# A change to a kernel

A Trainium2 kernel in raw Bass. Each change is traced through the code before it is run; then its result is given, and at the end why.

## The inputs

The reference program's inputs, by name, type and shape:

~~~text
x: float32 [2, 1024, 256]
ctx_512: float32 [2, 77, 128]
g_xattn: float32 [2]
g_ffn: float32 [2]
L0_xattn_Wq: float32 [256, 256]
L0_xattn_bq: float32 [256]
L0_xattn_Wk: float32 [128, 256]
L0_xattn_bk: float32 [256]
L0_xattn_Wv: float32 [128, 256]
L0_xattn_bv: float32 [256]
L0_ffn_w1: float32 [256, 1024]
L0_ffn_b1: float32 [1024]
L0_ffn_w2: float32 [1024, 256]
L0_ffn_b2: float32 [256]
L1_xattn_Wq: float32 [256, 256]
L1_xattn_bq: float32 [256]
L1_xattn_Wk: float32 [128, 256]
L1_xattn_bk: float32 [256]
L1_xattn_Wv: float32 [128, 256]
L1_xattn_bv: float32 [256]
L1_xattn_Wo: float32 [256, 256]
L1_xattn_bo: float32 [256]
L1_ffn_wg: float32 [256, 8]
L1_ffn_w1: float32 [8, 256, 1024]
L1_ffn_b1: float32 [8, 1024]
L1_ffn_w2: float32 [8, 1024, 256]
L1_ffn_b2: float32 [8, 256]
~~~

## The kernel

This version passes the check below. Parts that the changes do not touch are left out, as marked.

~~~python
from contextlib import ExitStack
import concourse.bass as bass
from concourse import mybir
F32 = mybir.dt.float32
F32R = mybir.dt.float32r
BF16 = mybir.dt.bfloat16
I32 = mybir.dt.int32
U32 = mybir.dt.uint32
ALU = mybir.AluOpType
ACT = mybir.ActivationFunctionType
AX_X = mybir.AxisListType.X
P = 128
GRID8 = 1.5 * 2.0 ** 15
GRID0 = 1.5 * 2.0 ** 23
STEP = 0.25
STEP_UNITS = 64
LN_EPS = 1e-5
GATE_EPS = 1e-9
ORDER = [0, 1, 2, 3, 5, 6, 7, 8, 4, 9]
ROUNDS = ([(0, c) for c in range(4)] + [(1, c) for c in range(4)]
          + [(2, 0), (2, 1), (2, 2), (3, 0), (2, 3), (3, 1), (3, 2), (3, 3), (3, 4)])
PIECES = [(0, 4), (4, 4), (8, 4), (12, 3), (15, 1)]
KEYS_SPLIT_AFTER = [1, 2, 4, 6]
LAG = 3
def bcast(ap, shape):
    return ap.to_broadcast(shape)
def flamingo_gated_two_layers(nc, x, ctx_512, g_xattn, g_ffn,
                              Wq0, bq0, Wk0, bk0, Wv0, bv0, w1_0, b1_0, w2_0, b2_0,
                              Wq1, bq1, Wk1, bk1, Wv1, bv1, Wo1, bo1, wg, w1, b1, w2, b2, out):
    B, S, D = x.shape
    KEYS, CD = ctx_512.shape[1:]
    FF = w1_0.shape[1]
    NE = wg.shape[1]
    TOK = B * S
    NT = TOK // P
    NC = NT // 4
    KD = D // P
    PAIRS = FF // (2 * P)
    HEADS, HD = 16, D // 16
    HH = HEADS // KD
    HK = HH * KEYS
    KJ = -(-HK // P)
    CAP = 2 * TOK // NE
    SLOT_TILES = NE * CAP // P
    KP = KEYS + 1
    NB_PAIRS = NC * PAIRS
    RING = 2 * PAIRS
    NS = 8
# ... lines 49 to 52 left out
    normed_rows = nc.dram_tensor("normed_rows", [TOK, D], F32).ap()
    normed_tiles = normed_rows.rearrange("(t p) d -> p t d", p=P)
    with ExitStack() as ctx:
        def sb(name, shape, dt=F32):
            return ctx.enter_context(nc.sbuf_tensor(name, shape, dt))
        def sem(name):
            return ctx.enter_context(nc.semaphore(name))
# ... lines 60 to 79 left out
        NBR = 8 + 8 * NE + 8
        biasT = sb("biasT", [P, NBR])
        ident = sb("ident", [P, P])
# ... lines 83 to 97 left out
        PS = ctx.enter_context(nc.psum_tensor("PS", [P, 8, 512], F32))
        B1_0, B1, BK0, BQ0, BQ1, BK1 = 0, 8, 8 + 8 * NE, 10 + 8 * NE, 12 + 8 * NE, 14 + 8 * NE
        def view(a, *shape):
            n = 1
            for s in shape:
                n *= s
            v = tmp[:, a:a + n]
            names = " ".join(f"d{i}" for i in range(len(shape)))
            if len(shape) == 1:
                return v
            return v.rearrange(f"p ({names}) -> p {names}", **{f"d{i}": s for i, s in enumerate(shape)})
        at = [0]
        def take(*shape):
            n = 1
            for s in shape:
                n *= s
            v = view(at[0], *shape)
            at[0] += n
            return v
# ... lines 117 to 147 left out
        hB = view(6144, 2, 2, 512)
        eC = view(0, 2, HEADS, KEYS)
        eT = view(2464, 2 * KJ, P)
        qT = view(5024, KD, 512)
        conc = view(6048, 2, D)
        concT = view(6560, 2, KD, P)
        yC = view(7072, 2, D)
        recC = view(7616, 2, HEADS)
        lgT = view(7648, 512)
        Kblk = kv[:, :].rearrange("p (a b n) -> p a b n", a=2, b=2)
        hT_hi_flat = hT_hi[:, :, :, :].rearrange("p a b n -> p (a b n)")
        hT_lo_flat = hT_lo[:, :, :, :].rearrange("p a b n -> p (a b n)")
        K_hi, K_lo = hT_hi_flat[:, 0:4 * HK], hT_lo_flat[:, 0:4 * HK]
        def part_of_keys(i):
            return Kblk[:, i % 2, i // 2, :], slice(i * HK, (i + 1) * HK)
        q_hi, q_lo = [a[:, 3072:3072 + KD * 512].rearrange("p (k n) -> p k n", k=KD)
                      for a in (hT_hi_flat, hT_lo_flat)]
        r_at = [3744]
        def small_take(*shape):
            n = 1
            for d in shape:
                n *= d
            v = view(r_at[0], *shape)
            r_at[0] += n
            return v
        logits = small_take(NT, NE)
        top = small_take(NT, NE)
# ... lines 175 to 200 left out
        sel_gate = view(2048, 1536).bitcast(BF16).rearrange("p (q a n) -> p q a n", q=32, a=3)
        onehotA = view(1024, 32, 32)
        b2e_bc = kv[:, 0:NE * D].rearrange("p (e d) -> p e d", e=NE)
        tg_unit = small[:, 19:20]
        pick_row = w_hi[:, 5, :, :, :].rearrange("p a b c -> p (a b c)").rearrange("p (r n) -> p r n", n=P)
        bias_hl, bias_hi = w_hi[:, 6, 0, 0, 0:P], w_hi[:, 6, 0, 1, 0:P]
        gD = view(0, 2, 2, 512)
        yD = view(2048, 2, 4, D)
        tD = view(4096, 4, D)
        T = PS[:, 0:2, :]
        H = PS[:, 2:6, :].rearrange("p (s f) n -> p s f n", s=2)
        O = PS[:, 6:8, :].rearrange("p b (t d) -> p (b t) d", d=D)
        ST = PS[0:KP, 2, :]
        SA = PS[:, 3, 0:4 * KEYS].rearrange("p (t n) -> p t n", t=4)
        ATA = PS[:, 2, :]
        SC = PS[:, 2:5, :]
        AT0, AT1, PV = PS[:, 5, :], PS[:, 6, :], PS[:, 7, 0:2 * (P + HH)]
        LG = PS[:, 1, 0:4 * NE].rearrange("p (t e) -> p t e", t=4)
        def score_pieces():
            return [(0, 0, 6 * KEYS, 0, 0), (0, 6 * KEYS, HK, 1, 0),
                    (1, 0, 4 * KEYS, 1, 2 * KEYS), (1, 4 * KEYS, HK, 2, 0)]
        x_loaded = [sem(f"x_loaded{c}") for c in range(NC)]
        first_loaded = sem("first_loaded")
        setup_loaded = sem("setup_loaded")
        late_loaded = sem("late_loaded")
        raw_loaded = [sem(f"raw_loaded{s}") for s in range(2)]
        consts_made = sem("consts_made")
        pool_chain = sem("pool_chain")
        dve_chain = sem("dve_chain")
        act_chain = sem("act_chain")
        setup_psum = sem("setup_psum")
        setup_sbuf = sem("setup_sbuf")
        keys_placed = sem("keys_placed")
        late_split = sem("late_split")
        tanh_ready = sem("tanh_ready")
        w_hi_ready = sem("w_hi_ready")
        w_lo_ready = sem("w_lo_ready")
        var_ready = sem("var_ready")
        rstd_ready = sem("rstd_ready")
# ... lines 240 to 260 left out
        grid_ready = sem("grid_ready")
# ... lines 262 to 274 left out
        klo_ready = sem("klo_ready")
        c_scores = sem("c_scores")
        c_shift = sem("c_shift")
        c_exp = sem("c_exp")
# ... lines 279 to 310 left out
        def round_of(stage, c):
            return ROUNDS.index((stage, c))
        NR = len(ROUNDS)
        def tiles_of(r):
            if r >= NR:
                return 0, 4
            stage, c = ROUNDS[r]
            return PIECES[c] if stage == 3 else (4 * c, 4)
        def saves_before(r):
            return sum(1 for q in range(r % 2, r, 2) if ROUNDS[q][0] == 3)
        def x_ready(eng, stage, c):
            if stage == 0:
                eng.wait_ge(x_loaded[c], 16)
            elif stage == 1:
                eng.wait_ge(x1_ready, 4 * (c + 1))
            elif stage == 2:
                eng.wait_ge(x2_ready, c + 1)
            else:
                eng.wait_ge(x3_ready, PIECES[c][0] + PIECES[c][1])
        def round_used(eng, r):
            s, c = ROUNDS[r] if r < NR else (4, 0)
            if s == 0:
                eng.wait_ge(a_columns, c + 1)
            elif s == 1:
                eng.wait_ge(hid_ready, PAIRS * (c + 1))
            elif s == 2:
                eng.wait_ge(q_ready, c + 1)
            elif s == 3:
                eng.wait_ge(lgT_ready, c + 1)
            else:
                eng.wait_ge(hid_ready, NB_PAIRS + PAIRS * (r - NR + 1))
        block = ctx.enter_context(nc.Block())
        N_FIRST, N_LATER = 9, 11
        @block.sync
        def _(sp):
            def first(dst, src):
                sp.dma_start(dst, src).then_inc(first_loaded, 16)
            def later(dst, src):
                sp.dma_start(dst, src).then_inc(setup_loaded, 16)
            def load_x(c):
                sp.dma_start(xr[:, 4 * c:4 * c + 4, :], xf[:, 4 * c:4 * c + 4, :]).then_inc(x_loaded[c], 16)
            load_x(0)
            first(ctx_sb[0:KEYS, :, :], ctx_512.rearrange("b k d -> k b d"))
# ... lines 354 to 373 left out
            for dst, src in ((wo[:, :, :], Wo1.rearrange("(k p) e -> p k e", p=P)),
                             (b2_bc[:, :], b2_0.partition_broadcast(P)), (bo_bc[:, :], bo1.partition_broadcast(P))):
                sp.dma_start(dst, src).then_inc(late_loaded, 16)
            def load_unit(u):
                p = u % PAIRS
                a, b = (w1_0, w2_0) if u < PAIRS else (w1[u // PAIRS - 1], w2[u // PAIRS - 1])
                if u >= 2:
                    sp.wait_ge(w_hi_ready, u - 1)
                    sp.wait_ge(w_lo_ready, u - 1)
                dst = w_raw[:, u % 2, :, :, :]
                sp.dma_start(dst[:, 0, :, :],
                             a.rearrange("(k p) f -> p k f", p=P)[:, :, 256 * p:256 * p + 256]
                             ).then_inc(raw_loaded[u % 2], 16)
                sp.dma_start(dst[:, 1, :, :],
                             b[256 * p:256 * p + 256, :].rearrange("(f p) d -> p f d", p=P)
                             ).then_inc(raw_loaded[u % 2], 16)
            def save(d):
                r = round_of(3, d)
                i, n = tiles_of(r)
                sp.wait_ge(x3_ready, i + n)
                sp.dma_start(out_tiles[:, i:i + n, :], xr[:, i:i + n, :]).then_inc(out_init, 16)
                sp.wait_ge(xn_ready, r + 1)
                sp.dma_start(normed_tiles[:, i:i + n, :], xn[:, r % 2, 0:n, :]).then_inc(xn_saved[r % 2], 16)
            for u in range(2 * PAIRS + 1):
                load_unit(u)
            save(0)
            load_unit(2 * PAIRS + 1)
            load_unit(2 * PAIRS + 2)
            save(1)
            load_unit(2 * PAIRS + 3)
            save(2)
            sp.wait_ge(c_scores, 2 * NT)
            sp.dma_start(b2e_bc, b2.rearrange("e d -> (e d)").partition_broadcast(P)
                         .rearrange("p (e d) -> p e d", e=NE)).then_inc(b2e_loaded, 16)
            save(3)
            save(4)
            for u in range(3 * PAIRS, (NE + 1) * PAIRS):
                load_unit(u)
        @block.gpsimd
        def _(pool):
            def link(ins, n=[0]):
                n[0] += 1
                ins.then_inc(pool_chain, 1)
                pool.wait_ge(pool_chain, n[0])
            pool.memset(minus_half[:, :], -0.5).then_inc(consts_made, 1)
            link(pool.memset(ident[:, :], 0.0))
            pool.affine_select(out=ident[:, :], in_=ident[:, :], compare_op=ALU.not_equal, fill=1.0,
                               base=0, pattern=[[-1, P]], channel_multiplier=1).then_inc(consts_made, 1)
            link(pool.memset(headmask, 1.0))
            link(pool.affine_select(out=headmask, in_=headmask, compare_op=ALU.is_ge, fill=0.0,
# ... lines 424 to 437 left out
            def power(r):
                pool.wait_ge(var_ready, r + 1)
                n = tiles_of(r)[1]
                pool.tensor_tensor(rstd[:, r % NS, 0:n], ve[:, r % NS, 0:n], minus_half[:, 0:n],
                                   ALU.pow).then_inc(rstd_ready, 1)
            def low_parts(u):
                pool.wait_ge(w_hi_ready, u + 1)
                pool.tensor_tensor(w_lo[:, u % RING, :, :, :].rearrange("p a b c -> p (a b c)"),
                                   w_raw[:, u % 2, :, :, :].rearrange("p a b c -> p (a b c)"),
                                   w_hi[:, u % RING, :, :, :].rearrange("p a b c -> p (a b c)").bitcast(F32),
                                   ALU.subtract).then_inc(w_lo_ready, 1)
# ... lines 449 to 451 left out
            for m in range(KD):
                for b in range(2):
                    pool.tensor_tensor(Kblk[:, m, b, :].rearrange("p (h k) -> p h k", h=HH),
                                       bcast(KT1[:, m, b, :].unsqueeze(1), [P, HH, KEYS]),
                                       bcast(headmask.unsqueeze(2), [P, HH, KEYS]), ALU.mult).then_inc(keys_placed, 1)
# ... lines 457 to 461 left out
            def low_keys(i):
                pool.wait_ge(khi_ready, i + 1)
                whole, here = part_of_keys(i)
                pool.tensor_tensor(K_lo[:, here], whole, K_hi[:, here].bitcast(F32),
                                   ALU.subtract).then_inc(klo_ready, 1)
            pool.wait_ge(hT_used, NB_PAIRS)
            pool.wait_ge(x2_ready, NC)
            flag = dict(allow_small_or_imprecise_dtypes=True)
            pool.iota(iota_e, pattern=[[1, NE]], base=0, channel_multiplier=0, **flag).then_inc(rt_consts, 1)
            pool.iota(iota_a, pattern=[[P, 32]], base=0, channel_multiplier=0, **flag).then_inc(rt_consts, 1)
# ... lines 472 to 495 left out
            def gather(e):
                if e == 0:
                    pool.wait_ge(idx_ready, 1)
                    for r in (NR, NR + 1):
                        pool.wait_ge(xn_saved[r % 2], 16 * saves_before(r))
                pool.wait_ge(tr_ready, NR + e - 1)
                for j in range(4):
                    a = 4 * e + j
                    pool.indirect_dma_start(xn[:, (NR + e) % 2, j, :], None, normed_rows,
                                            bass.IndirectOffsetOnAxis(ap=src_idx[:, a:a + 1].bitcast(U32), axis=0),
                                            bounds_check=TOK - 1, oob_is_err=False).then_inc(gathered[e % 2][j], 16)
            def scatter(e):
                if e == 0:
                    pool.wait_ge(out_init, 16 * len(PIECES))
                else:
                    pool.wait_ge(added, 64 * e)
                for j in range(4):
                    a = 4 * e + j
                    pool.wait_ge(y_ready, a + 1)
                    pool.indirect_dma_start(out_rows,
                                            bass.IndirectOffsetOnAxis(ap=dst_idx[:, a:a + 1].bitcast(U32), axis=0),
                                            yD[:, e % 2, j, :], None, bounds_check=TOK - 1, oob_is_err=False,
                                            compute_op=ALU.add).then_inc(added, 16)
# ... lines 519 to 526 left out
        def _(act):
            def link(ins, n=[0]):
                n[0] += 1
                ins.then_inc(act_chain, 1)
                act.wait_ge(act_chain, n[0])
            def x_hi(r):
                act.wait_ge(tr_ready, r + 1)
                if r >= 2:
                    round_used(act, r - 2)
                n = P * tiles_of(r)[1]
                act.activation(xT_hi[:, r % 2, :, 0:n], T[:, :, 0:n], ACT.Copy).then_inc(xhi_ready, 1)
            def high_parts(u):
                act.wait_ge(raw_loaded[u % 2], 32 * (u // 2 + 1))
                if u >= RING:
                    v = u - RING
                    last = NB_PAIRS if v < PAIRS else NB_PAIRS + v - PAIRS + 1
                    act.wait_ge(hT_used, last)
                if u == RING - 1:
                    act.wait_ge(a_scores, NC)
                act.activation(w_hi[:, u % RING, :, :, :].rearrange("p a b c -> p (a b c)"),
                               w_raw[:, u % 2, :, :, :].rearrange("p a b c -> p (a b c)"),
                               ACT.Copy).then_inc(w_hi_ready, 1)
# ... lines 549 to 568 left out
            def apply(r):
                act.wait_ge(shift_ready, 1 if r < 2 * NC else 2)
                act.wait_ge(tr_ready, r - 1)
                c = ROUNDS[r][1]
                if r >= NC + 3:
                    act.wait_ge(x2_ready, r - NC - 2)
                for i in range(4):
                    ins = act.activation(xn[:, r % 2, i, :], xr[:, 4 * c + i, :], ACT.Identity,
                                         bias=shift_by[:, r % 4, i:i + 1], scale=rstd[:, r % NS, i:i + 1])
                ins.then_inc(xn_ready, 1)
            def to_grid(g):
                act.wait_ge(hid_ready, g + 1)
                if g == 0:
                    act.wait_ge(late_split, 1)
                    act.wait_ge(keys_placed, 4)
                    act.wait_ge(val_copied, KJ)
                if g >= 2:
                    act.wait_ge(weighted, g - 1)
                act.activation(aB[:, g % 2, :, :], H[:, g % 2, :, :], ACT.Identity,
                               bias=small[:, 18:19]).then_inc(grid_ready, 1)
# ... lines 589 to 613 left out
            def copy_queries(c):
                act.wait_ge(q_ready, c + 1)
                for m in range(KD):
                    act.activation((qT if c == 0 else q_hi)[:, m, :], T[:, m, :], ACT.Identity,
                                   bias=biasT[:, BQ1 + m:BQ1 + m + 1]).then_inc(q_copied if c == 0 else qhi_ready, 1)
            def copy_logits(c):
                act.wait_ge(lgT_ready, c + 1)
                if c >= 1:
                    act.wait_ge(lg_ready, c)
                n = P * PIECES[c][1]
                act.activation(lgT[0:NE, 0:n], T[0:NE, 0, 0:n], ACT.Copy).then_inc(lgT_copied, 1)
            copy_queries(0)
            for t in range(NT + 2):
# ... lines 627 to 654 left out
                if t < NT:
# ... lines 656 to 659 left out
                    if t in KEYS_SPLIT_AFTER:
# ... lines 661 to 663 left out
                        whole, here = part_of_keys(i)
                        act.activation(K_hi[:, here], whole, ACT.Copy).then_inc(khi_ready, 1)
                    if t % 2 == 1:
                        high_parts(PAIRS + t // 2)
# ... lines 668 to 676 left out
            for G in range(NE * PAIRS):
# ... lines 678 to 681 left out
                for f in range(2):
                    col = B1 + 8 * e + 2 * p + f
                    act.activation(gD[:, G % 2, f, :], H[:, G % 2, f, :], ACT.Gelu,
                                   bias=biasT[:, col:col + 1]).then_inc(e_gelu, 1)
                if p == 2 and e + 1 < NE:
                    x_hi(NR + e + 1)
# ... lines 688 to 691 left out
        def _(dve):
            marks = [0]
            def mark(ins):
                marks[0] += 1
                ins.then_inc(dve_chain, 1)
                return marks[0]
            def link(ins):
                dve.wait_ge(dve_chain, mark(ins))
# ... lines 700 to 713 left out
            def apply(r):
                dve.wait_ge(rstd_ready, r + 1)
                if r >= 2:
                    dve.wait_ge(tr_ready, r - 1)
                if saves_before(r):
                    dve.wait_ge(xn_saved[r % 2], 16 * saves_before(r))
                first, n = tiles_of(r)
                for i in range(n):
                    ins = dve.tensor_scalar(xn[:, r % 2, i, :], xr[:, first + i, :],
                                            mv[:, r % NS, i, 0:1], rstd[:, r % NS, i:i + 1],
                                            ALU.subtract, ALU.mult)
                ins.then_inc(xn_ready, 1)
            def x_lo(r):
                dve.wait_ge(xhi_ready, r + 1)
                n = P * tiles_of(r)[1]
                dve.tensor_tensor(xT_lo[:, r % 2, :, 0:n], T[:, :, 0:n], xT_hi[:, r % 2, :, 0:n].bitcast(F32),
                                  ALU.subtract).then_inc(xlo_ready, 1)
# ... lines 731 to 755 left out
            def rest_of_setup():
                dve.tensor_copy(ctx_rep, bcast(ctxT.unsqueeze(2), [P, 2, HH, KEYS]))
                dve.wait_ge(setup_loaded, 16 * N_LATER)
                dve.wait_ge(setup_psum, 4)
                dve.tensor_tensor(V0[0:KEYS, :, :], PS[0:KEYS, 7, :].rearrange("p (b d) -> p b d", b=2),
                                  bcast(bv0_bc[0:KEYS, :].unsqueeze(1), [KEYS, 2, D]), ALU.add)
                for m in range(KD):
                    ins = dve.tensor_scalar(KT1[:, m, :, :], PS[:, 5, m * 2 * KEYS:(m + 1) * 2 * KEYS]
                                            .rearrange("p (b k) -> p b k", b=2),
                                            biasT[:, BK1 + m:BK1 + m + 1], None, ALU.add)
                ins.then_inc(setup_sbuf, 1)
# ... lines 767 to 779 left out
            for c in range(NC):
                dve.wait_ge(a_scores, c + 1)
                dve.tensor_reduce(nmaxA, SA, AX_X, ALU.max, negate=True).then_inc(a_max, 1)
                if c == 0:
                    rest_of_setup()
# ... lines 785 to 800 left out
                value_setup(c)
            dve.tensor_tensor(pick_row, bcast(ident[:, 0:8].unsqueeze(2), [P, 8, P]),
                              bcast(ident[:, 32:40].unsqueeze(2), [P, 8, P]), ALU.add)
            dve.tensor_copy(bias_hl[0:8, :], b1_rows[0:8, :])
            link(dve.tensor_copy(bias_hi[32:40, :], b1_rows[32:40, :]))
# ... lines 806 to 818 left out
            def shifts(r, n):
                dve.wait_ge(rstd_ready, r + n)
                here = slice(r % 4, r % 4 + n)
                at = slice(r % NS, r % NS + n)
                dve.scalar_tensor_tensor(out=shift_by[:, here, :], in0=mv[:, at, :, 0], scalar=-1.0,
                                         in1=rstd[:, at, :], op0=ALU.mult, op1=ALU.mult).then_inc(shift_ready, 1)
            shifts(NC + 1, 3)
            def segment(g):
                a, k = aB[:, g % 2, :, :], kB[:, g % 2, :, :]
                dve.wait_ge(grid_ready, g + 1)
                if g >= 2:
                    dve.wait_ge(quant_ready, g - 1)
                dve.tensor_scalar(k.bitcast(I32), a.bitcast(I32), -STEP_UNITS, None,
                                  ALU.bitwise_and).then_inc(knot_ready, 1)
                dve.wait_ge(knot_ready, g + 1)
                offset_at[g % 2] = mark(dve.tensor_scalar(a.bitcast(I32), a.bitcast(I32), STEP_UNITS - 1, None,
                                                          ALU.bitwise_and))
            offset_at = [0, 0]
            def interpolate(g):
                k = kB[:, g % 2, :, :]
                dve.wait_ge(gelu_ready, 2 * (g + 1))
                dve.tensor_tensor(k, k, g0B[:, g % 2, :, :], ALU.subtract).then_inc(rise_ready, 1)
                dve.wait_ge(dve_chain, offset_at[g % 2])
                dve.wait_ge(rise_ready, g + 1)
                dve.scalar_tensor_tensor(out=k, in0=k, scalar=256.0 / STEP_UNITS, in1=aB[:, g % 2, :, :].bitcast(I32),
                                         op0=ALU.mult, op1=ALU.mult).then_inc(weighted, 1)
            def quantise(g):
                dve.wait_ge(weighted, g + 1)
                if g >= 2:
                    dve.wait_ge(hlo_ready, g - 1)
                dve.scalar_tensor_tensor(out=hB[:, g % 2, :, :].bitcast(I32), in0=g0B[:, g % 2, :, :], scalar=256.0,
                                         in1=kB[:, g % 2, :, :], op0=ALU.mult, op1=ALU.add).then_inc(quant_ready, 1)
            def low_half(g):
                dve.wait_ge(hhi_ready, g + 1)
                if g >= 4:
                    dve.wait_ge(hT_used, g - 3)
                dve.scalar_tensor_tensor(out=hT_lo[:, g % 4, :, :], in0=hB[:, g % 2, :, :].bitcast(I32),
                                         scalar=2.0 ** -8, in1=hT_hi[:, g % 4, :, :].bitcast(F32),
                                         op0=ALU.mult, op1=ALU.subtract).then_inc(hlo_ready, 1)
            def ffn_output(c):
                dve.wait_ge(hT_used, PAIRS * (c + 1))
                dve.wait_ge(tr_ready, NC + c + 2)
                dve.scalar_tensor_tensor(out=xn[:, (c + 1) % 2, :, :].bitcast(I32), in0=O, scalar=256.0, in1=bcast(b2_bc[:, :].unsqueeze(1), [P, 4, D]),
                                         op0=ALU.mult, op1=ALU.add).then_inc(o_free, 1)
            def ffn_residual(c):
                dve.wait_ge(o_free, c + 1)
                dve.scalar_tensor_tensor(out=xr[:, 4 * c:4 * c + 4, :], in0=xn[:, (c + 1) % 2, :, :].bitcast(I32),
                                         scalar=tg_unit,
                                         in1=xr[:, 4 * c:4 * c + 4, :], op0=ALU.mult,
                                         op1=ALU.add).then_inc(x2_ready, 1)
            def shift(t):
                dve.wait_ge(c_scores, 2 * t + 1)
                if t >= 2:
                    dve.wait_ge(c_trA, 2 * (t - 1))
                    dve.wait_ge(c_trB, t - 1)
                big = SC[:, 0:2, 0:6 * KEYS].rearrange("p b (h k) -> p b h k", k=KEYS)
                rest = SC[:, 2, 0:4 * KEYS].rearrange("p (h k) -> p h k", k=KEYS)
                mx = nmaxC[:, t % 2, :]
                dve.tensor_reduce(mx[:, 0:12].rearrange("p (b h) -> p b h", b=2), big, AX_X, ALU.max, negate=True)
                dve.wait_ge(c_scores, 2 * t + 2)
                link(dve.tensor_reduce(mx[:, 12:16], rest, AX_X, ALU.max, negate=True))
                dve.tensor_tensor(eC[:, t % 2, 0:12, :].rearrange("p (b h) k -> p b h k", b=2), big,
                                  bcast(mx[:, 0:12].rearrange("p (b h) -> p b h", b=2).unsqueeze(3),
                                        [P, 2, 6, KEYS]), ALU.add).then_inc(c_shift, 1)
                dve.tensor_tensor(eC[:, t % 2, 12:16, :], rest, bcast(mx[:, 12:16].unsqueeze(2), [P, 4, KEYS]),
                                  ALU.add).then_inc(c_shift, 1)
            for g in range(NB_PAIRS + LAG):
                r = NC + g // PAIRS + 1
                if g < NB_PAIRS:
                    segment(g)
                    if g % PAIRS == 2:
                        x_lo(r)
                if 1 <= g <= NB_PAIRS:
                    interpolate(g - 1)
                    if g % PAIRS == 2 and g > PAIRS:
                        ffn_output(g // PAIRS - 1)
                        ffn_residual(g // PAIRS - 1)
                if 2 <= g <= NB_PAIRS + 1:
                    low_half(g - 2)
# ... lines 898 to 908 left out
            def normalise(s):
                dve.wait_ge(c_pv, s + 1)
                pv = PV.rearrange("p (m n) -> p m n", m=2)
                rc = recC[:, s % 2, :].rearrange("p (m h) -> p m h", m=2)
                if s >= 2:
                    dve.wait_ge(c_ctr, s - 1)
                link(dve.reciprocal(rc, pv[:, :, P:P + HH]))
                dve.tensor_tensor(conc[:, s % 2, :].rearrange("p (m h d) -> p m h d", m=2, h=HH),
                                  pv[:, :, 0:P].rearrange("p m (h d) -> p m h d", h=HH),
                                  bcast(rc.unsqueeze(3), [P, 2, HH, HD]), ALU.mult).then_inc(c_conc, 1)
            def low_queries(c):
                for m in range(KD):
                    dve.wait_ge(qhi_ready, KD * (c - 1) + m + 1)
                    dve.scalar_tensor_tensor(out=q_lo[:, m, :], in0=T[:, m, :], scalar=biasT[:, BQ1 + m:BQ1 + m + 1],
                                             in1=q_hi[:, m, :].bitcast(F32), op0=ALU.add,
                                             op1=ALU.subtract).then_inc(q_copied, 1)
            def heads_residual(s):
                dve.wait_ge(c_wo, s + 1)
                y = yC[:, s % 2, :]
                dve.tensor_tensor(y, AT1[:, 256:512], bo_bc[:, :], ALU.add).then_inc(c_wofree, 1)
                dve.wait_ge(c_wofree, s + 1)
                dve.scalar_tensor_tensor(out=xr[:, s, :], in0=y, scalar=tg[:, 1:2], in1=xr[:, s, :],
                                         op0=ALU.mult, op1=ALU.add).then_inc(x3_ready, 1)
            def take_logits(c):
                dve.wait_ge(lg_ready, c + 1)
                first, n = PIECES[c]
                dve.tensor_copy(logits[:, first:first + n, :], LG[:, 0:n, :]).then_inc(lg_copied, 1)
            def top_two(c):
                first, n = PIECES[c]
                here = slice(first, first + n)
                dve.wait_ge(lg_copied, c + 1)
                for t in range(first, first + n):
                    ins = dve.max(top[:, t, :], logits[:, t, :])
                link(ins)
                for t in range(first, first + n):
                    ins = dve.max_index(topi[:, t, :].bitcast(U32), top[:, t, :], logits[:, t, :])
                link(ins)
                link(dve.tensor_copy(ixf[:, :, here], topi[:, here, 0:2].bitcast(U32).rearrange("p t k -> p k t")))
                if c == 0:
                    dve.wait_ge(rt_consts, 6)
                for k in range(2):
                    ins = dve.tensor_tensor(mask_bf[:, :, k, here].rearrange("p e t -> p t e"),
                                            bcast(ixf[:, k, here].unsqueeze(2), [P, n, NE]),
                                            bcast(iota_e.unsqueeze(1), [P, n, NE]), ALU.is_equal)
# ... lines 953 to 1012 left out
            def rows_hot(part):
                q = 8 * part
                dve.tensor_tensor(onehotB[:, q:q + 8, :], bcast(bl[:, q:q + 8].unsqueeze(2), [P, 8, P]),
                                  bcast(iota_b.unsqueeze(1), [P, 8, P]), ALU.is_equal).then_inc(rt_hot, 1)
# ... lines 1017 to 1053 left out
            def split_hidden(G):
                k = NB_PAIRS + G
                dve.wait_ge(e_gelu, 2 * (G + 1))
                dve.wait_ge(hT_used, k - 3)
                dve.tensor_copy(hT_hi[:, k % 4, :, :], gD[:, G % 2, :, :]).then_inc(hhi_ready, 1)
                dve.wait_ge(hhi_ready, k + 1)
                dve.tensor_tensor(hT_lo[:, k % 4, :, :], gD[:, G % 2, :, :],
                                  hT_hi[:, k % 4, :, :].bitcast(F32), ALU.subtract).then_inc(hlo_ready, 1)
            def low_parts(u):
                dve.wait_ge(w_hi_ready, u + 1)
                dve.tensor_tensor(w_lo[:, u % RING, :, :, :].rearrange("p a b c -> p (a b c)"),
                                  w_raw[:, u % 2, :, :, :].rearrange("p a b c -> p (a b c)"),
                                  w_hi[:, u % RING, :, :, :].rearrange("p a b c -> p (a b c)").bitcast(F32),
                                  ALU.subtract).then_inc(w_lo_ready, 1)
# ... lines 1068 to 1074 left out
                def add_bias(tiles):
                    dve.tensor_tensor(tD[:, tiles, :], O[:, tiles, :],
                                      bcast(b2e_bc[:, e, :].unsqueeze(1), [P, tiles.stop - tiles.start, D]),
                                      ALU.add).then_inc(sum_ready, 1)
                def scale(tiles):
                    for j in range(tiles.start, tiles.stop):
                        dve.tensor_scalar(yD[:, e % 2, j, :], tD[:, j, :], slot_gate[:, 4 * e + j:4 * e + j + 1],
                                          None, ALU.mult).then_inc(y_ready, 1)
# ... lines 1083 to 1112 left out
        def _(pe):
            def split_mm(o, lhs, rhs, start, stop, skip=False):
                (lh, ll), (rh, rl) = lhs, rhs
                pe.matmul(o, lh, rh, start=start, stop=False, skip_group_check=skip)
                pe.matmul(o, lh, rl, start=False, stop=False, skip_group_check=skip)
                return pe.matmul(o, ll, rh, start=False, stop=stop, skip_group_check=skip)
            def transpose_x(r):
                if r < NR:
                    pe.wait_ge(xn_ready, r + 1)
                T_free()
                turned[0] += 1
                for i in range(tiles_of(r)[1]):
                    if r >= NR:
                        e = r - NR
                        pe.wait_ge(gathered[e % 2][i], 16 * (e // 2 + 1))
                    for k in range(KD):
                        ins = pe.transpose(T[:, k, P * i:P * i + P], xn[:, r % 2, i, P * k:P * k + P], ident[:, :])
                ins.then_inc(tr_ready, 1)
            def xT(r, k, a=0, n=512):
                return xT_hi[:, r % 2, k, a:a + n], xT_lo[:, r % 2, k, a:a + n]
            turned, queries, logit_chunks, logit_rows = [0], [0], [0], [0]
            def T_free():
                if turned[0]:
                    pe.wait_ge(xlo_ready, turned[0])
                if queries[0]:
                    pe.wait_ge(q_copied, KD * queries[0])
                if logit_chunks[0]:
                    pe.wait_ge(lgT_copied, logit_chunks[0])
                if logit_rows[0]:
                    pe.wait_ge(lg_copied, logit_rows[0])
            def keep_warm(bank, n):
                for _ in range(n):
                    pe.matmul(PS[:, bank, :].rearrange("p (a b) -> p a b", a=4), ones_bf[:, :],
                              bcast(ones_bf[:, :].unsqueeze(1), [P, 4, P]), start=True, stop=True)
# ... lines 1147 to 1157 left out
            ins.then_inc(setup_psum, 1)
            def keys(bank, w):
                for m in range(KD):
                    ins = pe.matmul(PS[:, bank, m * 2 * KEYS:(m + 1) * 2 * KEYS], w[:, P * m:P * m + P],
                                    ctxT.rearrange("p b k -> p (b k)"), start=True, stop=True)
                return ins
# ... lines 1164 to 1177 left out
            def values(j):
                n = min(P, HK - j * P)
                if j >= 2:
                    pe.wait_ge(val_copied, j - 1)
                for b in range(2):
                    rows = ctx_rep[:, b, :, :].rearrange("p h k -> p (h k)")[:, P * j:P * j + n]
                    ins = pe.matmul(PS[0:n, 4 + j % 2, D * b:D * b + D], rows, wv1_sb, start=True, stop=True)
                ins.then_inc(val_psum, 1)
            keep_warm(7, 5)
            pe.wait_ge(setup_sbuf, 3)
            for c in range(NC):
# ... lines 1189 to 1213 left out
                for i in range(4):
                    ins = pe.transpose(ATA[0:KEYS, P * i:P * i + P], eA[:, i, :], ident[:, :])
                ins.then_inc(a_tr, 1)
                if c >= 1:
# ... lines 1218 to 1220 left out
                for i in range(4):
                    ins = pe.matmul(O[:, i, :], eAT[0:KEYS, P * i:P * i + P], V0[0:KEYS, b, :],
                                    start=True, stop=True)
                ins.then_inc(a_pv, 1)
            values(KJ - 1)
            def unit_of(g):
                return g % PAIRS if g < NB_PAIRS else g - NB_PAIRS + PAIRS
            def hidden(g):
                r = NC + g // PAIRS if g < NB_PAIRS else NR + (g - NB_PAIRS) // PAIRS
                u = unit_of(g)
                pe.wait_ge(xlo_ready, r + 1)
                pe.wait_ge(w_lo_ready, u + 1)
                if 2 <= g < NB_PAIRS:
                    pe.wait_ge(grid_ready, g - 1)
                elif g == 0:
                    pe.wait_ge(a_trcopied, NC)
                elif g == 1:
                    pe.wait_ge(val_copied, KJ)
                elif g >= NB_PAIRS + 2:
                    pe.wait_ge(e_gelu, 2 * (g - NB_PAIRS - 1))
                if g == 0:
                    pe.wait_ge(bias_split, 1)
                for f in range(2):
                    if g < NB_PAIRS:
                        pe.matmul(H[:, g % 2, f, :].rearrange("p (a b) -> p a b", a=4),
                                  bias_hl, bcast(pick_row[:, 2 * (g % PAIRS) + f, :].unsqueeze(1), [P, 4, P]),
                                  start=True, stop=False)
                    for k in range(KD):
                        w = [a[:, u % RING, 0, k, P * f:P * f + P] for a in (w_hi, w_lo)]
                        ins = split_mm(H[:, g % 2, f, :], w, xT(r, k), k == 0 and g >= NB_PAIRS, k == KD - 1)
                ins.then_inc(hid_ready, 1)
            def project(g):
                u = unit_of(g)
                n, p = divmod(g, PAIRS)
                pe.wait_ge(hlo_ready, g + 1)
                if p == 0 and 0 < n <= NC:
# ... lines 1257 to 1259 left out
                for i in range(4):
                    for f in range(2):
                        h = [a[:, g % 4, f, P * i:P * i + P] for a in (hT_hi, hT_lo)]
                        w = [a[:, u % RING, 1, f, :] for a in (w_hi, w_lo)]
                        first = p == 0 and f == 0 and i % 2 == 0
                        last = p == PAIRS - 1 and f == 1 and i % 2 == 1
                        ins = split_mm(O[:, i, :], h, w, first, last, skip=True)
                    if i == 1 and p == PAIRS - 1:
                        ins.then_inc(half_done, 1)
                ins.then_inc(hT_used, 1)
            def queries_of(c):
                pe.wait_ge(xlo_ready, round_of(2, c) + 1)
                T_free()
                for m in range(KD):
                    for k in range(KD):
                        w = [a[:, k, P * m:P * m + P] for a in (wq_hi, wq_lo)]
                        ins = split_mm(T[:, m, :], w, xT(round_of(2, c), k), k == 0, k == KD - 1)
                ins.then_inc(q_ready, 1)
                queries[0] += 1
            def scores(t, pieces):
                b = t // (NT // 2)
                here = slice(P * (t % 4), P * (t % 4) + P)
                for m, a, z, bank, col in pieces:
                    if t < 4:
                        ins = pe.matmul(SC[:, bank, col:col + z - a], qT[:, m, here],
                                        Kblk[:, m, b, a:z], start=True, stop=True)
                    else:
                        n = max(z - a, 256)
                        at_key = (2 * b + m) * HK + a
                        keys_hl = [k[:, at_key:at_key + n] for k in (K_hi, K_lo)]
                        ins = split_mm(SC[:, bank, col:col + n], (q_hi[:, m, here], q_lo[:, m, here]),
                                       keys_hl, True, True)
                return ins
            keep_warm(3, 12)
            for g in range(NB_PAIRS + LAG):
                if g == NB_PAIRS:
                    pe.wait_ge(late_split, 1)
                    queries_of(0)
                if g == NB_PAIRS + 2:
                    pe.wait_ge(keys_placed, 4)
                    pe.wait_ge(q_copied, KD)
                    pe.wait_ge(grid_ready, NB_PAIRS)
                    scores(0, score_pieces()[0:3]).then_inc(c_scores, 1)
                    scores(0, score_pieces()[3:4]).then_inc(c_scores, 1)
                if g < NB_PAIRS:
                    hidden(g)
                    if g % PAIRS == 2:
                        transpose_x(NC + g // PAIRS + 1)
                if g == LAG:
                    pe.wait_ge(x1_ready, NT)
                    keep_warm(6, 36)
                if g >= LAG:
                    project(g - LAG)
            pe.wait_ge(late_loaded, 48)
            def logits_columns(c):
                r = round_of(3, c)
                pe.wait_ge(xlo_ready, r + 1)
                T_free()
                n = P * PIECES[c][1]
                for k in range(KD):
                    ins = split_mm(T[0:NE, 0, 0:n], (wg_hi[:, k, :], wg_lo[:, k, :]), xT(r, k, 0, n),
                                   k == 0, k == KD - 1)
                ins.then_inc(lgT_ready, 1)
                logit_chunks[0] += 1
            def logits_rows(c):
                pe.wait_ge(lgT_copied, c + 1)
                for i in range(PIECES[c][1]):
                    ins = pe.transpose(LG[:, i, :], lgT[0:NE, P * i:P * i + P], ident[0:NE, 0:NE])
                ins.then_inc(lg_ready, 1)
                logit_rows[0] += 1
            def turn_heads(s):
                pe.wait_ge(c_conc, s + 1)
                pe.wait_ge(c_copB, min(s + 2, NT))
                if s >= 1:
                    pe.wait_ge(c_wofree, s)
                for k in range(KD):
                    ins = pe.transpose(AT1[:, P * k:P * k + P], conc[:, s % 2, P * k:P * k + P], ident[:, :])
                ins.then_inc(c_ctr, 1)
            def turn(s, q, dst):
                m, j = divmod(ORDER[q], KJ)
                n = min(P, HK - j * P)
                e = eC[:, s % 2, :, :].rearrange("p h k -> p (h k)")
                return pe.transpose(dst[0:n, :], e[:, m * HK + j * P:m * HK + j * P + n], ident[:, :])
            pe.wait_ge(o_free, NC)
            for t in range(1, NT + 2):
                c = t // 4
                s = t - 1
                if 1 <= t <= NT:
                    pe.wait_ge(c_exp, 2 * s + 1)
                    if s >= 1:
                        pe.wait_ge(c_copA, 2 * s)
                    for q in range(4):
                        ins = turn(s, q, AT0[:, P * q:P * q + P])
                    ins.then_inc(c_trA, 1)
                if t < NT:
                    if t in (4, NT // 2):
                        pe.wait_ge(klo_ready, 2 * (t // (NT // 2) + 1))
                    pe.wait_ge(q_copied, KD * (c + 1))
                    pe.wait_ge(c_shift, 2 * t)
                    scores(t, score_pieces()[0:2])
                if 1 <= t <= NT:
                    pe.wait_ge(c_exp, 2 * s + 2)
                    if s >= 2:
                        pe.wait_ge(c_wofree, s - 1)
                    for q in range(4):
                        ins = turn(s, 4 + q, AT1[:, P * q:P * q + P])
                    ins.then_inc(c_trB, 1)
                    pe.wait_ge(c_copA, 2 * s + 1)
                    for q in range(2):
                        ins = turn(s, 8 + q, AT0[:, P * q:P * q + P])
                    ins.then_inc(c_trA, 1)
                if t < NT:
                    scores(t, score_pieces()[2:3]).then_inc(c_scores, 1)
                    scores(t, score_pieces()[3:4]).then_inc(c_scores, 1)
                    if t % 4 == 2 and c + 1 < NC:
                        transpose_x(round_of(2, c + 1))
                    if t % 4 == 3 and c + 1 < NC:
                        queries_of(c + 1)
                if t % 4 == 0 and c >= 2:
                    transpose_x(round_of(3, c - 2))
                if t % 4 == 1 and c >= 2:
                    logits_columns(c - 2)
                if 1 <= t <= NT:
                    b = s // (NT // 2)
                    if s >= 1:
                        pe.wait_ge(c_conc, s)
                    pv = PV.rearrange("p (m n) -> p m n", m=2)
                    for q, jj in enumerate(ORDER):
                        if q == 4:
                            pe.wait_ge(c_copB, s + 1)
                        if q == 8:
                            pe.wait_ge(c_copA, 2 * s + 2)
                            if t >= 2:
                                turn_heads(t - 2)
                        m, j = divmod(jj, KJ)
                        n = min(P, HK - j * P)
                        ins = pe.matmul(pv[:, m, :], eT[0:n, q, :], Vblk[0:n, j, 2 * b + m, :],
                                        start=(q == 0), stop=(q == 2 * KJ - 1), skip_group_check=True)
                    ins.then_inc(c_pv, 1)
                if t > NT:
# ... lines 1400 to 1418 left out
            marks = mask_bf[:, :, :, :].rearrange("p e k t -> p (e k t)")
            pe.matmul(PS[:, 5, 0:256], tri[:, :], marks, start=True, stop=True)
            pe.matmul(PS[:, 5, 256:512], ones_bf[:, :], marks, start=True, stop=True).then_inc(rt_rank, 1)
            keep_warm(3, 0)
            pe.wait_ge(rt_sel, 2)
# ... lines 1424 to 1428 left out
            def gates_of_slots():
                pe.wait_ge(rt_hot, 5)
                T_free()
                for q in range(32):
                    ins = pe.matmul(T[:, 0, 0:96], onehotB[:, q, :],
                                    sel_gate[:, q, :, :].rearrange("p a n -> p (a n)"),
                                    start=(q == 0), stop=(q == 31))
                ins.then_inc(rt_slots, 1)
# ... lines 1437 to 1450 left out
_INS = ["x", "ctx_512", "g_xattn", "g_ffn",
# ... lines 1452 to 1456 left out
def kernel(**inputs):
# ... lines 1458 to 1462 left out
    for name in _INS:
        a = np.ascontiguousarray(inputs[name])
        arrays[f"in_{name}"] = a
        args.append(nc.dram_tensor(f"in_{name}", a.shape, mybir.dt.from_np(a.dtype), kind="ExternalInput").ap())
    out = nc.dram_tensor("out", inputs["x"].shape, F32, kind="ExternalOutput").ap()
# ... lines 1468 to 1471 left out
~~~

## The check

Each version is built for the chip and then run in the instruction-level simulator with its race detector on. The run must end, and the outputs must be finite and agree with the reference within bounds. A version can fail by a data race, a semaphore race, a deadlock, NaN or inf, wrong values, a read of memory that it has not written, or a refusal by the build. The simulator fills memory that was never written with NaN and refuses most reads of bytes that still belong to an earlier tile.

## Change 1, to the kernel above

~~~diff
--- before.py
+++ after.py
@@ -216,9 +216,8 @@
         SC = PS[:, 2:5, :]
         AT0, AT1, PV = PS[:, 5, :], PS[:, 6, :], PS[:, 7, 0:2 * (P + HH)]
         LG = PS[:, 1, 0:4 * NE].rearrange("p (t e) -> p t e", t=4)
-        def score_pieces():
-            return [(0, 0, 6 * KEYS, 0, 0), (0, 6 * KEYS, HK, 1, 0),
-                    (1, 0, 4 * KEYS, 1, 2 * KEYS), (1, 4 * KEYS, HK, 2, 0)]
+        def score_set(i):
+            return [pair for pair in (i, 3 + i, 6 + i) if pair < HEADS // 2]
         x_loaded = [sem(f"x_loaded{c}") for c in range(NC)]
         first_loaded = sem("first_loaded")
         setup_loaded = sem("setup_loaded")
@@ -874,9 +873,10 @@
                 big = SC[:, 0:2, 0:6 * KEYS].rearrange("p b (h k) -> p b h k", k=KEYS)
                 rest = SC[:, 2, 0:4 * KEYS].rearrange("p (h k) -> p h k", k=KEYS)
                 mx = nmaxC[:, t % 2, :]
-                dve.tensor_reduce(mx[:, 0:12].rearrange("p (b h) -> p b h", b=2), big, AX_X, ALU.max, negate=True)
+                dve.tensor_reduce(mx[:, 12:16], rest, AX_X, ALU.max, negate=True)
                 dve.wait_ge(c_scores, 2 * t + 2)
-                link(dve.tensor_reduce(mx[:, 12:16], rest, AX_X, ALU.max, negate=True))
+                link(dve.tensor_reduce(mx[:, 0:12].rearrange("p (b h) -> p b h", b=2), big, AX_X, ALU.max,
+                                       negate=True))
                 dve.tensor_tensor(eC[:, t % 2, 0:12, :].rearrange("p (b h) k -> p b h k", b=2), big,
                                   bcast(mx[:, 0:12].rearrange("p (b h) -> p b h", b=2).unsqueeze(3),
                                         [P, 2, 6, KEYS]), ALU.add).then_inc(c_shift, 1)
@@ -1276,19 +1276,26 @@
                         ins = split_mm(T[:, m, :], w, xT(round_of(2, c), k), k == 0, k == KD - 1)
                 ins.then_inc(q_ready, 1)
                 queries[0] += 1
-            def scores(t, pieces):
+            def scores(t, i):
                 b = t // (NT // 2)
                 here = slice(P * (t % 4), P * (t % 4) + P)
-                for m, a, z, bank, col in pieces:
-                    if t < 4:
-                        ins = pe.matmul(SC[:, bank, col:col + z - a], qT[:, m, here],
-                                        Kblk[:, m, b, a:z], start=True, stop=True)
-                    else:
-                        n = max(z - a, 256)
+                places = []
+                for pair in score_set(i):
+                    m, strip = divmod(pair, 4)
+                    rows = slice(32 * strip, 32 * strip + 32)
+                    a = 2 * KEYS * strip
+                    bank, slot = divmod(pair, 3)
+                    o = SC[:, bank, 2 * KEYS * slot:2 * KEYS * slot + 2 * KEYS]
+                    places.append((o, rows, m, a))
+                if t < 4:
+                    for o, rows, m, a in places:
+                        ins = pe.matmul(o, qT[rows, m, here], Kblk[rows, m, b, a:a + 2 * KEYS], start=True, stop=True)
+                    return ins
+                for n, (q, k) in enumerate(((q_hi, K_hi), (q_hi, K_lo), (q_lo, K_hi))):
+                    for o, rows, m, a in places:
                         at_key = (2 * b + m) * HK + a
-                        keys_hl = [k[:, at_key:at_key + n] for k in (K_hi, K_lo)]
-                        ins = split_mm(SC[:, bank, col:col + n], (q_hi[:, m, here], q_lo[:, m, here]),
-                                       keys_hl, True, True)
+                        ins = pe.matmul(o, q[rows, m, here], k[rows, at_key:at_key + 2 * KEYS],
+                                        start=(n == 0), stop=(n == 2))
                 return ins
             keep_warm(3, 12)
             for g in range(NB_PAIRS + LAG):
@@ -1299,8 +1306,12 @@
                     pe.wait_ge(keys_placed, 4)
                     pe.wait_ge(q_copied, KD)
                     pe.wait_ge(grid_ready, NB_PAIRS)
-                    scores(0, score_pieces()[0:3]).then_inc(c_scores, 1)
-                    scores(0, score_pieces()[3:4]).then_inc(c_scores, 1)
+                    for i in range(3):
+                        if i >= 1:
+                            pe.transpose(AT0[:, 0:P], ident[:, :], ident[:, :])
+                        ins = scores(0, i)
+                        if i >= 1:
+                            ins.then_inc(c_scores, 1)
                 if g < NB_PAIRS:
                     hidden(g)
                     if g % PAIRS == 2:
@@ -1356,7 +1367,7 @@
                         pe.wait_ge(klo_ready, 2 * (t // (NT // 2) + 1))
                     pe.wait_ge(q_copied, KD * (c + 1))
                     pe.wait_ge(c_shift, 2 * t)
-                    scores(t, score_pieces()[0:2])
+                    scores(t, 0)
                 if 1 <= t <= NT:
                     pe.wait_ge(c_exp, 2 * s + 2)
                     if s >= 2:
@@ -1364,13 +1375,15 @@
                     for q in range(4):
                         ins = turn(s, 4 + q, AT1[:, P * q:P * q + P])
                     ins.then_inc(c_trB, 1)
+                if t < NT:
+                    scores(t, 1).then_inc(c_scores, 1)
+                if 1 <= t <= NT:
                     pe.wait_ge(c_copA, 2 * s + 1)
                     for q in range(2):
                         ins = turn(s, 8 + q, AT0[:, P * q:P * q + P])
                     ins.then_inc(c_trA, 1)
                 if t < NT:
-                    scores(t, score_pieces()[2:3]).then_inc(c_scores, 1)
-                    scores(t, score_pieces()[3:4]).then_inc(c_scores, 1)
+                    scores(t, 2).then_inc(c_scores, 1)
                     if t % 4 == 2 and c + 1 < NC:
                         transpose_x(round_of(2, c + 1))
                     if t % 4 == 3 and c + 1 < NC:
~~~

### Trace

1. The diff, hunk by hunk.
 - `score_pieces()` goes; `score_set(i)` returns pair indices.
 - `shift(t)`: the two reductions swap, so `rest` (`SC` bank 2) follows `c_scores >= 2t+1` and `big` (`SC` banks 0 and 1) follows `2t+2`.
 - `scores(t, i)`: 32-partition slices of `qT`, `Kblk`, `q_hi`, `q_lo`, `K_hi`, `K_lo`; writes two-head slots in `SC`.
 - Tile 0: three sets, with transposes into `AT0` before sets 1 and 2.
 - Loop, tile t: `scores(t, 0)` replaces pieces 0 and 1.
 - Loop: set 1 goes after the `c_trB` transposes and before the `c_copA` wait; set 2 goes after the second `c_trA` group. Each increments `c_scores` once.

2. Sizes. `eC = view(0, 2, HEADS, KEYS)` ends where `eT = view(2464, ...)` starts, which fits KEYS = 77. `conc` takes 512 words for `2, D`, so D = 256, KD = 2, HD = 16, HH = 8. Then HK = 616 and KJ = 5, matching the ten entries of `ORDER`.

3. Do the new pieces cover the old layout? HEADS // 2 = 8, so the sets are (0, 3, 6), (1, 4, 7) and (2, 5). With `bank, slot = divmod(pair, 3)` and 154 columns per slot:
 - pairs 0, 1, 2 fill bank 0, columns 0 to 461;
 - pairs 3, 4, 5 fill bank 1, columns 0 to 461;
 - pairs 6, 7 fill bank 2, columns 0 to 307.
 The old list put heads 0–5, 6–11 and 12–15 in those places. `big` reads 462 columns of two banks and `rest` 308 of the third, so every byte read is written. The last slot ends at 462, below 512.

4. Does a 32-row contraction drop terms? The keys are placed as `KT1` times `headmask`, by head: head h has 16 rows. Strip s holds heads 2s and 2s+1 in rows 32s to 32s+31, and its columns start at `a = 154*s`. For pair 7, `divmod(7, 4)` gives m = 1, strip 3, rows 96–127, columns 462–615: heads 14 and 15 and their own keys. The mask's second select is not printed, but its name, the HH shape and the per-head use fit a block diagonal; omitted rows then contribute zeros. `at_key = (2*b + m)*HK + a` matches `part_of_keys(i)`, where i = m + 2b. For b = 1, m = 1, strip 3 the slice is 2310:2464, ending exactly at 4*HK.

5. Are the operands legal? Both operands start at the same partition, one of 0, 32, 64, 96, with 32 rows, and the output has 128 partitions from 0. The Trainium skill's TensorE page allows row positions 0/32/64/96 taken from the operand starts. N = 154 is within one bank. The old `max(z-a, 256)` padding disappears; is it needed for legality? `logits_columns` at the last piece issues the same three high/low products with n = 128, so a count under 256 is accepted there. 154 is even, and the offsets 154, 308 and 462 are even too. Whether the builder objects to anything else about partition 96 is not shown.

6. Can two row tiles write one bank together? The skill's PSUM page says different row tiles writing one bank × quadrant collide. Within the sets:
 - set 0: row strips 0, 3, 2 into banks 0, 1, 2;
 - set 1: strips 1, 0, 3 into banks 0, 1, 2;
 - set 2: strips 2, 1 into banks 0, 1.
 No bank is shared inside a set. For t >= 4 the outer loop over the three products returns to each bank with the same strip. Between sets a different strip enters bank 0, so the separator matters.

7. Separators. For t = 0, a transpose of `ident[:, :]`, 128 input rows, stands before sets 1 and 2. For t >= 1, set 0 to set 1 has four `turn(s, 4 + q, AT1...)`, and set 1 to set 2 has `turn(s, 8 + q, AT0...)`. Their input is `e[:, ...]`, all 128 partitions, also when n = 104 for j = 4. Such a transpose occupies all row groups: it shares rows with each earlier strip and each later one. Overlap needs differing row groups, and matmuls start and complete in program order. At t = NT-1 = 15 these turns still run (1 <= 15 <= NT). After set 2, a full transpose, `queries_of`, `logits_columns` or the first PV matmul with `eT[0:128]` follows; the next tile's set 0 comes after four more `turn`s. After tile 0, `project` follows with 128-row operands. The set boundaries are separated.

8. Does the new t = 0 transpose hit a live bank? `AT0` is bank 5, part of `H` for odd g. `pe.wait_ge(grid_ready, NB_PAIRS)` precedes it, and for g < NB_PAIRS `to_grid` is the printed reader of `H`, through to the last g. The value copies from bank 5 ended before `hidden(1)`, by `val_copied >= KJ`. No later reader wants those bytes before tile 1's turns rewrite them. `ident` is fp32, like bank 5. This hazard is covered.

9. Accumulation bits. For t >= 4, set 0 opens three groups, one each in banks 2, 3, 4, and closes each at n == 2. Set 1's `start` clears the bank's bits only after set 0's groups closed; data stays. No two groups are open in one bank, so no partial sum is overwritten.

10. DVE against PE. `c_scores` reaches 2t+1 on set 1's last matmul, pair 7, and in-order completion makes pair 6 finished too: `SC` bank 2 is complete. DVE then reads PS bank 4 while set 2 writes PS banks 2 and 3: no shared bank. `big` is read after 2t+2, when set 2 is complete. Had the old reduction order stayed, bank 0 would have been read under writes, but the swap removes that. Two increments per tile still give 2, 4, ..., 2*NT = 32, so SP's `wait_ge(c_scores, 2 * NT)` is met only after the last set.

11. Reuse of `SC` and `mx`. `pe.wait_ge(c_shift, 2*t)` stands before set 0 and covers both additions of tile t-1, which follow both reductions. The link now sits on the `big` reduction, second in the queue. Is the unlinked `rest` result visible to the second `tensor_tensor`? VectorE is strict FIFO, one linked DVE operation and its semaphore wait intervene, and another addition runs between too. That closes it.

12. Deadlock. Set 1 moved ahead of `wait_ge(c_copA, 2*s+1)`, so the odd `c_scores` value comes earlier; the even one stays behind that wait as before. DVE blocked at 2t+2 needs PE past `c_copA`, whose first half for s follows the first `c_trA`. The copying lines are omitted, but formerly both increments lay behind that wait, so the new order adds no dependency. `klo_ready` and `q_copied` still precede set 0 at t = 4 and 8.

13. Weighing. No printed fault is found. The riskiest access is the strip change within PS banks 2 and 3, closed by the full-row `turn` and `ident` transposes; next is the early read of `rest`, closed by `scores(t, 1).then_inc(c_scores, 1)` completing both bank-4 pairs. Remaining doubt lies with the build's treatment of row strips, partition 96 above all. The forecast is a pass.

Verdict before the run: it passes the check (chance of passing: 80 in 100).

### Result

The version failed with a data race.

~~~text
PsumBankConflict: PSUM bank conflict (core 0): PE WRITE(PS) and the earlier PE WRITE(PS) both use PSUM bank 2, partitions 0-31, and nothing orders them: the earlier instruction is PE instruction #922 and engine PE is only synchronized with PE instructions through #873. PSUM collision: two Tensor Engine matmuls from different row tiles (stationary operands at SBUF partitions 0 and 32, tiling mode 32x128) write the same PSUM bank quadrant (partitions 0-127 and 0-127) without ordering. The PE array runs different row tiles of one tiling mode concurrently; on trn2 this is NRT error 1004 (PSUM_COLLISION) at 4 or more fp32 columns per matmul and silently wrong sums at 1-2 columns.
Prior Instruction I-3875 :  PE Matmult wait:S[grid_ready]>=16 out=[dt.float32@PS_set+1024:[[4096, 128], [1, 154]]] in=[dt.float32@kv_set:[[2464, 32], [1, 154]], dt.float32@tmp_set+5024:[[8192, 32], [1, 128]]] start_tensor_calc=True stop_tensor_calc=True tile_size=(32, 128) tile_position=(0, 0) 
Current Instruction I-3879 :  PE Matmult out=[dt.float32@PS_set+1178:[[4096, 128], [1, 154]]] in=[dt.float32@kv_set+79002:[[2464, 32], [1, 154]], dt.float32@tmp_set+267168:[[8192, 32], [1, 128]]] start_tensor_calc=True stop_tensor_calc=True tile_size=(32, 128) tile_position=(32, 0) 
~~~

## Trying a fix

The message names two tile-0 score matmuls: I-3875 is pair 0 of set 0 (row position 0, PS bank 2, #922), and I-3879 is pair 1 of set 1 (row position 32, the next 154 columns). Between them come pairs 3 and 6 and the `pe.transpose(AT0...)`. The change split the 128-row contraction into strips and relied on full-row transposes as separators, but PE is synchronized only through #873: queue order is no completion wait. Step 7 therefore closed step 6's hazard wrongly. The loop has the same slip between sets 0 and 1, and 1 and 2. A repair can make PE wait for the earlier set's last matmul. Set 0 gets its own count; set 1 already raises `c_scores`. Tile to tile, `c_shift` already covers set 2. Waits inside `scores` serve both call places and make tile 0's transposes needless.

~~~diff
--- before.py
+++ after.py
@@ -274,4 +274,5 @@
         klo_ready = sem("klo_ready")
         c_scores = sem("c_scores")
+        c_first = sem("c_first")
         c_shift = sem("c_shift")
         c_exp = sem("c_exp")
@@ -1278,4 +1279,8 @@
                 queries[0] += 1
             def scores(t, i):
+                if i == 1:
+                    pe.wait_ge(c_first, t + 1)
+                elif i == 2:
+                    pe.wait_ge(c_scores, 2 * t + 1)
                 b = t // (NT // 2)
                 here = slice(P * (t % 4), P * (t % 4) + P)
@@ -1308,9 +1313,5 @@
                     pe.wait_ge(grid_ready, NB_PAIRS)
                     for i in range(3):
-                        if i >= 1:
-                            pe.transpose(AT0[:, 0:P], ident[:, :], ident[:, :])
-                        ins = scores(0, i)
-                        if i >= 1:
-                            ins.then_inc(c_scores, 1)
+                        scores(0, i).then_inc(c_scores if i else c_first, 1)
                 if g < NB_PAIRS:
                     hidden(g)
@@ -1368,5 +1369,5 @@
                     pe.wait_ge(q_copied, KD * (c + 1))
                     pe.wait_ge(c_shift, 2 * t)
-                    scores(t, 0)
+                    scores(t, 0).then_inc(c_first, 1)
                 if 1 <= t <= NT:
                     pe.wait_ge(c_exp, 2 * s + 2)
~~~

Each set now starts only after the previous set's last matmul has completed, and matmuls complete in program order, so every earlier strip is finished too. `c_first` reaches t+1 at set 0 of tile t, and `c_scores` reaches 2t+1 at set 1; both waits name increments already issued by PE, so no deadlock arises. One semaphore is added. Remaining risks are the semaphore total and a fault in the split-product tiles from t = 4 on. A pass is likely. Chance of passing: 85 in 100.

The patched version passed the check.

The run confirms that the waits on `c_first` and `c_scores` satisfy the check in tile 0 and the loop, and that no second fault shows; the patched version was not run on a chip. The patch cures the fault: PE now waits for completion where only queue order stood. It gives up any overlap between successive sets of a tile and tile 0's `ident` transposes, and keeps the strips and the reduction swap.

## Why change 1 failed

The deciding rule is that different row tiles of one tiling mode need ordering even where their bytes in one PSUM bank quadrant are disjoint; the message reports it for outputs of 154 columns each at `PS_set+1024` and `PS_set+1178`, which do not overlap, and the Trainium skill's PSUM page leaves that synchronization to software. Before the change every score matmul used all 128 rows, so there was one row tile. Harm on a chip is unclear: adjacent row tiles would collide, but the effect of a full-row transpose between them was not run.

The trace in hindsight. Step 7 went wrong in its conclusion, "The set boundaries are separated." It took a full-row instruction for ordering, although step 6 had already stated the collision rule. In-order start and completion does not keep two matmuls from being in flight together, since one drains while the next fills.

Step 13 repeated the error by calling the transposes the closing lines. It also left one bank out of the strip change: by step 6's list PS bank 4 passes from strip 2 (pair 6, set 0) to strip 3 (pair 7, set 1) as well.

Step 7 also credited the four `turn` calls before the next tile's set 0, whereas the order there comes from `pe.wait_ge(c_shift, 2 * t)` through the DVE's waits on `c_scores`. The address, column and strip counts in steps 3 to 6 recount correctly; the legality doubt about partition 96 did not materialise in the patched version.

To carry over. When a change splits matmuls into row tiles, list for each PSUM bank and 32-partition quadrant the row tiles that write it in turn. A full-row transpose between them does not count as ordering for this check.
